# Reassigned PSUM banks for the support and edge products, with relaxed and reordered waits at the layer boundary and in the first attention tile's preparation

A Trainium2 kernel in raw Bass, reviewed for correctness before it was run.

## The reference

~~~python
import numpy as np
import jax
import jax.numpy as jnp
def _softmax(x, axis=-1):
    return jax.nn.softmax(x, axis=axis)
def _gelu(x):
    return jax.nn.gelu(x, approximate=True)
def _silu(x):
    return jax.nn.silu(x)
def _sigmoid(x):
    return jax.nn.sigmoid(x)
def _layernorm(x, axis=-1, eps=1e-05):
    m = jnp.mean(x, axis=axis, keepdims=True)
    v = jnp.var(x, axis=axis, keepdims=True)
    return (x - m) / jnp.sqrt(v + eps)
def _scatter_add(tgt, idx, src, axis=0):
    return tgt.at[idx].add(src)
def _segment_sum(src, seg, n):
    return jax.ops.segment_sum(src, seg, n)
kernel_name = 'mk_adj_preln_d2_adj_r2_e0e623'
def setup_inputs(seed: int=0):
    np.random.seed(seed)
    _w = jnp.asarray
    def _rec_inputs():
        import jax
        import jax.numpy as jnp
        _gk = jax.random.key(seed)
        x = -0.0005963 + 1.001 * jax.random.normal(jax.random.fold_in(_gk, 1), (3327, 256), jnp.float32)
        _w = (1.0 + jnp.arange(3327, dtype=jnp.float32)) ** (-0.5)
        _w = _w / _w.mean()
        _pij = jnp.clip(0.00240457 * _w[:, None] * _w[None, :], 0.0, 1.0)
        _a = jax.random.uniform(jax.random.fold_in(_gk, 2), (3327, 3327)) < _pij
        _af = _a.astype(jnp.float32)
        adj = _af
        return (x, adj)
    x, adj = _rec_inputs()
    def _L0_gnn_setup():
        import jax, jax.numpy as jnp
        import numpy as np
        N = 3072
        D_IN = 256
        D_OUT = 256
        DENSITY = 0.005
        key = jax.random.key(seed)
        ks = jax.random.split(key, 12)
        x = jax.random.normal(ks[0], (N, D_IN), dtype=jnp.float32)
        adj_a = (jax.random.uniform(ks[1], (N, N)) < DENSITY).astype(jnp.float32)
        adj_b = (jax.random.uniform(ks[2], (N, N)) < DENSITY).astype(jnp.float32)
        W_sa = jax.random.normal(ks[3], (D_IN, D_OUT), dtype=jnp.float32) * (1.414 / np.sqrt(D_IN + D_OUT))
        a_sa = jax.random.normal(ks[4], (1, 2 * D_OUT), dtype=jnp.float32) * (1.414 / np.sqrt(1 + 2 * D_OUT))
        stdv = 1.0 / np.sqrt(D_OUT)
        W_gcnb = jax.random.uniform(ks[5], (D_IN, D_OUT), minval=-stdv, maxval=stdv, dtype=jnp.float32)
        b_gcnb = jax.random.uniform(ks[6], (D_OUT,), minval=-stdv, maxval=stdv, dtype=jnp.float32)
        s = 1.0 / np.sqrt(2 * D_IN)
        Wa = jax.random.uniform(ks[7], (1, 2 * D_IN), minval=-s, maxval=s, dtype=jnp.float32)
        ba = jax.random.uniform(ks[8], (1,), minval=-s, maxval=s, dtype=jnp.float32)
        Wb = jax.random.uniform(ks[9], (1, 2 * D_IN), minval=-s, maxval=s, dtype=jnp.float32)
        bb = jax.random.uniform(ks[10], (1,), minval=-s, maxval=s, dtype=jnp.float32)
        return {'x': x, 'adj_a': adj_a, 'adj_b': adj_b, 'W_sa': W_sa, 'a_sa': a_sa, 'W_gcnb': W_gcnb, 'b_gcnb': b_gcnb, 'Wa': Wa, 'ba': ba, 'Wb': Wb, 'bb': bb}
    _L0_gnn_all = _L0_gnn_setup()
    _L0_gnn_in = {k: v for k, v in _L0_gnn_all.items() if k in ('W_sa', 'a_sa', 'W_gcnb', 'b_gcnb', 'Wa', 'ba', 'Wb', 'bb')}
    del _L0_gnn_all
    def _L1_gnn_setup():
        import jax, jax.numpy as jnp
        import numpy as np
        N = 4096
        D_IN = 256
        D_OUT = 256
        NEG_BIG = -9000000000000000.0
        key = jax.random.key(seed)
        kx, ka, kw, kb, kn, ke = jax.random.split(key, 6)
        x = jax.random.normal(kx, (N, D_IN), dtype=jnp.float32)
        adj = (jax.random.uniform(ka, (N, N)) > 0.9).astype(jnp.float32)
        stdv = 1.0 / np.sqrt(D_OUT)
        weight = jax.random.uniform(kw, (D_IN, D_OUT), minval=-stdv, maxval=stdv, dtype=jnp.float32)
        bias = jax.random.uniform(kb, (D_OUT,), minval=-stdv, maxval=stdv, dtype=jnp.float32)
        node_w = jax.random.uniform(kn, (D_IN, 1), minval=-1.0, maxval=1.0, dtype=jnp.float32)
        stdv_e = 1.0 / np.sqrt(D_IN)
        edge_w = jax.random.uniform(ke, (D_IN, D_IN), minval=-stdv_e, maxval=stdv_e, dtype=jnp.float32)
        return {'x': x, 'adj': adj, 'weight': weight, 'bias': bias, 'node_w': node_w, 'edge_w': edge_w}
    _L1_gnn_all = _L1_gnn_setup()
    _L1_gnn_in = {k: v for k, v in _L1_gnn_all.items() if k in ('weight', 'bias', 'node_w', 'edge_w')}
    del _L1_gnn_all
    return {'x': x, 'adj': adj, 'L0_gnn_W_sa': _L0_gnn_in['W_sa'], 'L0_gnn_a_sa': _L0_gnn_in['a_sa'], 'L0_gnn_W_gcnb': _L0_gnn_in['W_gcnb'], 'L0_gnn_b_gcnb': _L0_gnn_in['b_gcnb'], 'L0_gnn_Wa': _L0_gnn_in['Wa'], 'L0_gnn_ba': _L0_gnn_in['ba'], 'L0_gnn_Wb': _L0_gnn_in['Wb'], 'L0_gnn_bb': _L0_gnn_in['bb'], 'L1_gnn_weight': _L1_gnn_in['weight'], 'L1_gnn_bias': _L1_gnn_in['bias'], 'L1_gnn_node_w': _L1_gnn_in['node_w'], 'L1_gnn_edge_w': _L1_gnn_in['edge_w']}
def reference(x, adj, L0_gnn_W_sa, L0_gnn_a_sa, L0_gnn_W_gcnb, L0_gnn_b_gcnb, L0_gnn_Wa, L0_gnn_ba, L0_gnn_Wb, L0_gnn_bb, L1_gnn_weight, L1_gnn_bias, L1_gnn_node_w, L1_gnn_edge_w):
    import jax
    import jax.numpy as jnp
    def _L0_gnn_ref(x, adj_a, adj_b, W_sa, a_sa, W_gcnb, b_gcnb, Wa, ba, Wb, bb):
        import jax, jax.numpy as jnp
        import numpy as np
        N = 3072
        D_IN = 256
        D_OUT = 256
        DENSITY = 0.005
        type_sum_a = adj_a @ x
        type_sum_b = adj_b @ x
        attn_a = jax.nn.sigmoid(jnp.concatenate([type_sum_a, x], axis=1) @ Wa.T + ba)
        attn_b = jax.nn.sigmoid(jnp.concatenate([type_sum_b, x], axis=1) @ Wb.T + bb)
        h = x @ W_sa
        Hd = h.shape[1]
        s_left = h @ a_sa[0, :Hd]
        s_right = h @ a_sa[0, Hd:]
        scores = s_left[:, None] + s_right[None, :]
        e = jnp.where(adj_a != 0, jnp.exp(-jax.nn.leaky_relu(scores, 0.01)), 0.0)
        attn = e / (jnp.sum(e, axis=1, keepdims=True) + 1e-05)
        x_a = attn @ h
        x_b = adj_b @ (x @ W_gcnb) + b_gcnb
        return jax.nn.sigmoid(attn_a * x_a + attn_b * x_b)
    def _L1_gnn_ref(x, adj, weight, bias, node_w, edge_w):
        import jax, jax.numpy as jnp
        import numpy as np
        N = 4096
        D_IN = 256
        D_OUT = 256
        NEG_BIG = -9000000000000000.0
        node_att = jax.nn.softmax(x @ node_w, axis=0)
        h = x @ edge_w
        e = h @ h.T
        e = jnp.where(adj > 0, e, NEG_BIG)
        edge_att = jax.nn.softmax(e, axis=1)
        combined_att = node_att * edge_att
        support = x @ weight
        output = adj * combined_att @ support
        return output + bias
    h = jnp.maximum(_layernorm(x, axis=-1), 0.0)
    x = x + _L0_gnn_ref(h, adj, adj, L0_gnn_W_sa, L0_gnn_a_sa, L0_gnn_W_gcnb, L0_gnn_b_gcnb, L0_gnn_Wa, L0_gnn_ba, L0_gnn_Wb, L0_gnn_bb)
    h = jnp.maximum(_layernorm(x, axis=-1), 0.0)
    x = x + _L1_gnn_ref(h, adj, L1_gnn_weight, L1_gnn_bias, L1_gnn_node_w, L1_gnn_edge_w)
    return x
_drawn_inputs = setup_inputs
def setup_inputs(seed=0):
    import zlib
    import numpy as np
    out = dict(_drawn_inputs(seed))
    spreads = {}
    factors = {'L0_gnn_a_sa': 8.0,
     'L0_gnn_b_gcnb': 8.0,
     'L0_gnn_Wa': 4.339,
     'L1_gnn_weight': 8.0,
     'L1_gnn_node_w': 8.0,
     'L1_gnn_edge_w': 8.0}
    for name, (base, spread) in spreads.items():
        noise = np.random.default_rng([zlib.crc32(name.encode()), seed]).standard_normal(out[name].shape)
        drawn = base * np.exp(spread * noise) if base else spread * noise
        out[name] = jnp.asarray(drawn.astype(out[name].dtype))
    for name, factor in factors.items():
        out[name] = (out[name] * factor).astype(out[name].dtype)
    return out
~~~

## The kernel before

This version passed the check below.

Parts that the change does not touch are left out, as marked.

~~~python
from contextlib import ExitStack
import concourse.bass as bass
from concourse import mybir
from concourse.alu_op_type import AluOpType as ALU
ACT = mybir.ActivationFunctionType
F32, F16, BF16, U32, I32 = mybir.dt.float32, mybir.dt.float16, mybir.dt.bfloat16, mybir.dt.uint32, mybir.dt.int32
X, XY = mybir.AxisListType.X, mybir.AxisListType.XY
P = 128
BANK = 512
H_SCALE = 16.0
W_TOP = 64.0
OUT_SCALE = 1.0 / 16.0
UNSCALE = 1.0 / (H_SCALE * W_TOP * OUT_SCALE)
G_SCALE = 1024.0
MASKED = 1.0e30
LN_EXP_SCALE = 8.317766166719343
EPS_LN, EPS_ATT = 1e-5, 1e-5
RSQRT_BITS = 1597463007.0
SA, GC, ED, WT, ND, SM = 0, 256, 512, 768, 1024, 1025
WCOLS = 1032
GROUPS = [(SA, 256), (GC, 256), (ED, 256), (WT, 256), (ND, 1), (SM, 6)]
SPLITS = [(ND, 7), (GC, 256), (SA, 256), (ED, 512)]
G_SA, G_GC, G_ED, G_WT, G_ND, G_SM = range(6)
U_R, U_L = SM + 4, SM + 5
def build(nc, x, adj, W_sa, a_sa, W_gcnb, b_gcnb, Wa, ba, Wb, bb, weight, bias, node_w, edge_w, out):
    N, D = x.shape
    KC = D // P
    T = -(-N // P)
    NP = T * P
    TAIL = N - (T - 1) * P
    assert D == 256 and T % 2 == 0 and 0 < TAIL < P
    CHUNKS = [(c, min(BANK, NP - c)) for c in range(0, NP, BANK)]
    NCH = len(CHUNKS)
    CV = D + 2
    BPB = BANK // P
    GROUPS_T = [(g, min(2 * BPB, T - g)) for g in range(0, T, 2 * BPB)]
    NG = len(GROUPS_T)
    X_PARTS = [(0, 6), (6, 6), (12, 6), (18, T - 18)]
    W_LOADS = 11
    RB = 4
    LOOPED = (T - RB) // RB * RB
    SUP = 4
    assert NG == 4
    assert NCH == 7
    PAIRS = T // 2
    SB = 4
    assert PAIRS % 2 == 1 and PAIRS > 2 * SB
    with ExitStack() as ctx:
        def sb(name, shape, dt=F32):
            return ctx.enter_context(nc.sbuf_tensor(name, shape, dt))
        def sem(name):
            return ctx.enter_context(nc.semaphore(name))
# ... lines 53 to 111 left out
        chain_t = chain[:, :, :].rearrange("p b (t i) -> p b t i", i=P)
        run_max = slb[:, 0:BANK]
        wall = chain[:, 0, 0:KC * WCOLS].rearrange("p (k c) -> p k c", k=KC)
        arow = chain[:, 1, 0:2 * D].rearrange("p (q c) -> p q c", q=2)
        scrap = chain[:, 1, 2 * D:4 * D].rearrange("p (q c) -> p q c", q=2)
        smr = chain[0:6, 1, :]
        def col(n):
            return cvec[:, n:n + 1]
        srmin, nmx, nmx_all, gbias, zmax, zmax_all, zsum, zsum_all, zinv, l1scale, lnb, fac, lowest = map(col, range(13))
        adj_turned = nc.dram_tensor("adj_turned", [T, P, NP], F16, kind="Internal").ap()
        sl_row = nc.dram_tensor("sl_row", [1, NP], F32, kind="Internal").ap()
        tb = [ctx.enter_context(nc.psum_tensor(f"turn{k}", [P, BANK], F32)) for k in range(4)]
        acc_a = [ctx.enter_context(nc.psum_tensor(f"acc_a{b}", [P, BANK], F32)) for b in range(2)]
        acc_b = [ctx.enter_context(nc.psum_tensor(f"acc_b{b}", [P, BANK], F32)) for b in range(2)]
        sc_bank, mx_bank, bc_bank = tb, acc_a[0], acc_a[1]
        edge_bank = [[acc_a[0], acc_a[1]], [tb[2], tb[3]]]
        y_bank, v_bank = tb, acc_a + acc_b
        tb16 = [bank[:, :].bitcast(F16) for bank in tb]
        pad_zero = sem("pad_zero")
        x_loaded = [sem(f"x_loaded{n}") for n in range(len(X_PARTS))]
        cast_ok = sem("cast_ok")
        w_pow2 = sem("w_pow2")
        w_loaded, b_loaded = sem("w_loaded"), sem("b_loaded")
        adj_ready = [sem(f"adj_ready{b}") for b in range(2)]
        adj_pad = sem("adj_pad")
        ident_ok = sem("ident_ok")
        pool_sum = sem("pool_sum")
        u_ok = sem("u_ok")
        w_amax = sem("w_amax")
        w_scaled, w_hi, w_split = sem("w_scaled"), sem("w_hi"), sem("w_split")
        dve = sem("dve")
# ... lines 143 to 204 left out
        adj_rows = adj[:, :]
        def split_product(pe, psum, parts_l, parts_r, start=True, stop=True):
            n = len(parts_l[0])
            for i, (a, c) in enumerate((a, c) for k in range(n) for a, c in
# ... lines 209 to 218 left out
        def _(sp):
# ... lines 220 to 238 left out
            load(2, 0)
            sp.wait_ge(small_out, NCH)
            sp.dma_start(sl_row[:, :], smr[5:6, :]).then_inc(sl_stored, 16)
            sp.wait_ge(sl_stored, 16)
            sp.dma_start(slb[:, :], sl_row[0, :].partition_broadcast(P)).then_inc(slb_ok, 16)
            sp.wait_ge(cast_ok, 2)
            load(3, 1)
# ... lines 246 to 275 left out
        def _(pool):
# ... lines 277 to 305 left out
            def low(t, b, first):
                pool.wait_ge(num_hi, t + 1)
                if not first:
                    pool.wait_ge(v_done, t - 1)
                nc.gpsimd.tensor_tensor(num[:, b, 1], chain_t[:, b], num[:, b, 0], ALU.subtract).then_inc(num_lo, 1)
            cast(1, 1)
            low(0, 0, True)
# ... lines 313 to 321 left out
            def make_mask(par):
                pool.wait_ge(raw_loaded[par], 16)
                nc.gpsimd.tensor_scalar(mask_all[par], raw[par], MASKED, -MASKED, ALU.mult, ALU.add).then_inc(mb_ok, 1)
            make_mask(0)
            pool.wait_ge(z_ok, T)
            nc.gpsimd.affine_select(out=nodes[:, T - 1:T], in_=nodes[:, T - 1:T], compare_op=ALU.is_gt,
                                    fill=-MASKED, base=TAIL, pattern=[[0, 1]], channel_multiplier=-1).then_inc(pool_sum, 1)
            pool.wait_ge(zmax_in, 1)
            nc.gpsimd.partition_all_reduce(zmax_all, zmax, P, bass.bass_isa.ReduceOp.max).then_inc(pool_sum, 1)
            pool.wait_ge(zexp_ok, 1)
            nc.gpsimd.partition_all_reduce(zsum_all, zsum, P, bass.bass_isa.ReduceOp.add).then_inc(pool_sum, 1)
            def low(t, u, par):
                pool.wait_ge(expd, t + 1)
                nc.gpsimd.tensor_tensor(num[:, u, 1], scores[par][:, :, u, :], num[:, u, 0], ALU.subtract).then_inc(p_lo, 1)
            make_mask(1)
            for u in range(2):
# ... lines 338 to 346 left out
        def _(act):
# ... lines 348 to 359 left out
            def high(layer, t, b):
                act.wait_ge(hn_turned, T * layer + t + 1)
                nc.scalar.activation(rows_t[:, 0, :, bass.ds(t * P, P)],
                                     tb[b][:, 0:D].rearrange("p (k n) -> p k n", k=KC), ACT.Relu).then_inc(rows_hi, 1)
            def small_row(k, c, w):
                act.wait_ge(small_mm, k + 1)
                nc.scalar.activation(smr[:, bass.ds(c, w)], acc_a[0][0:6, 0:w], ACT.Copy, scale=fac[0:6]).then_inc(small_out, 1)
            for t in range(BPB):
                high(0, t, t % RB)
# ... lines 369 to 380 left out
            def y_high(t, b):
                act.wait_ge(y_mm, t + 1)
                nc.scalar.activation(y_hi[:, bass.ds(t, 1), 0:D].squeeze(), y_bank[b][:, 0:D], ACT.Copy,
                                     scale=OUT_SCALE).then_inc(y_hi_ok, 1)
            with act.Fori(0, T // RB * RB - RB + 1, RB) as t0:
                for b in range(RB):
# ... lines 387 to 389 left out
            act.wait_ge(g_ok, 1)
            nc.scalar.activation(gcol[:, :], sm[:, :, 4], ACT.Exp, bias=gbias, scale=-0.01).then_inc(gcol_ok, 1)
            nc.scalar.activation(eps_col[:, :], sm[:, :, 5], ACT.Exp, bias=gbias, scale=0.01).then_inc(gcol_ok, 1)
            act.wait_ge(gcol_ok, 3)
            def v_high(t, b):
                act.wait_ge(v_mm, t + 1)
                nc.scalar.activation(v_hi[:, bass.ds(t, 1), 0:D].squeeze(), v_bank[b][:, 0:D], ACT.Copy,
                                     scale=tmp_t[:, bass.ds(t, 1)]).then_inc(v_hi_ok, 1)
            def gate_tanh(t, b):
                act.wait_ge(gate_in, t + 1)
                nc.scalar.activation(tg[:, b, :], gates[:, b, :], ACT.Tanh, scale=0.5).then_inc(gate_out, 1)
            def mix_tanh(t, b):
                act.wait_ge(mix_in, t + 1)
                nc.scalar.activation(act_out[:, b, :], mix[:, b, :], ACT.Tanh, scale=0.5).then_inc(mix_out, 1)
            def expo(t, b):
                act.wait_ge(relu_ok, t + 1)
                nc.scalar.activation(chain[:, b, :], chain[:, b, :], ACT.Exp, scale=-0.99).then_inc(exp_ok, 1)
            def turned(t, b, g, early=False):
                act.wait_ge(turn_mm, NG * t + g + 1)
# ... lines 409 to 413 left out
                nc.scalar.activation(adj_t[:, b, m:m + n].rearrange("p t i -> p (t i)"), tb16[g][:, 0:n * P],
                                     ACT.Copy).then_inc(turn_out, 1)
            def numer_high(t, b, early=False):
                act.wait_ge(mask_ok, t + 1)
                if not early:
                    act.wait_ge(v_done, t - 1)
                nc.scalar.activation(num[:, b, 0], chain_t[:, b], ACT.Copy).then_inc(num_hi, 1)
            for t in range(RB):
                v_high(t, t)
            for g in range(NG):
                turned(0, 0, g, True)
            def v_highs(start, end):
                with act.Fori(start, end - RB + 1, RB) as t0:
                    for b in range(RB):
                        v_high(t0 + b, b)
            v_highs(RB, 5 * RB)
            expo(0, 0)
            v_highs(5 * RB, T // RB * RB)
            for t in range(T // RB * RB, T):
                v_high(t, t % RB)
            for g in range(NG):
                turned(1, 1, g, True)
            numer_high(0, 0, True)
            expo(1, 1)
            numer_high(1, 1, True)
            with act.Fori(2, T - 1, 2) as t0:
                for b in range(2):
                    t = t0 + b
                    gate_tanh(t - 2, b)
                    expo(t, b)
                    turned(t, b, 0)
                    turned(t, b, 1)
                    mix_tanh(t - 2, b)
                    turned(t, b, 2)
                    turned(t, b, 3)
                    numer_high(t, b)
            gate_tanh(T - 2, 0)
            mix_tanh(T - 2, 0)
            act.wait_ge(v_done, T - 1)
            for t in range(RB):
                high(1, t, t)
            gate_tanh(T - 1, 1)
            mix_tanh(T - 1, 1)
            def support_high(t, b):
                act.wait_ge(supp_mm, t + 1)
                nc.scalar.activation(nodes[:, bass.ds(t, 1)], acc_b[b][:, D:D + 1], ACT.Copy, scale=fac).then_inc(z_ok, 1)
                nc.scalar.activation(s_hi[:, bass.ds(t, 1), 0:D].squeeze(), acc_b[b][:, 0:D], ACT.Copy,
                                     scale=OUT_SCALE).then_inc(supp_hi, 1)
            act.wait_ge(fac_ok, 2)
            with act.Fori(RB, T // RB * RB - RB + 1, RB) as t0:
                for b in range(RB):
                    high(1, t0 + b, b)
                    support_high(t0 + b - SUP, (b - SUP) % 2)
            for t in range(T // RB * RB, T + SUP):
                if t < T:
                    high(1, t, t % RB)
                support_high(t - SUP, (t - SUP) % 2)
            def edge_high(k, c, w, par):
                for m in range(KC):
                    act.wait_ge(edge_mm, KC * k + m + 1)
                    nc.scalar.activation(eh_t[0][:, m, bass.ds(c, w)], edge_bank[par][m][:, 0:w], ACT.Copy,
                                         scale=OUT_SCALE).then_inc(edge_hi, 1)
            with act.Fori(0, NCH - 2, 2) as k0:
                for par in range(2):
                    edge_high(k0 + par, (k0 + par) * BANK, BANK, par)
            edge_high(NCH - 1, *CHUNKS[-1], 0)
            act.wait_ge(zneg_ok, 1)
            nc.scalar.activation(nodes[:, :], nodes[:, :], ACT.Exp, bias=zmax_all, accum_out=zsum).then_inc(zexp_ok, 1)
            def make_mask(q, par):
                act.wait_ge(raw_loaded[par], 8 * (q - par) + 16)
                nc.scalar.activation(mask_all[par], raw[par], ACT.Identity, bias=lowest, scale=MASKED).then_inc(mb_ok, 1)
            def numer(t, u, par, first=False):
                act.wait_ge(sub_ok, t + 1)
                if not first:
                    act.wait_ge(o_mm, t - 1)
                nc.scalar.activation(num[:, u, 0], scores[par][:, :, u, :], ACT.Exp, bias=lnb,
                                     scale=l1scale).then_inc(p_hi, 1)
                act.wait_ge(p_hi, t + 1)
                nc.scalar.activation(scores[par][:, :, u, :], scores[par][:, :, u, :], ACT.Exp, bias=lnb,
                                     scale=l1scale).then_inc(expd, 1)
            def store(t):
                act.wait_ge(o_ok, t + 1)
                act.dma_start(out[bass.ds(t * P, P), :], xres[:, bass.ds(t, 1), :].squeeze()).then_inc(stored, 16)
            def pair(p, par, first=False, masks_left=True):
                numer(2 * p, 0, par, first)
# ... lines 499 to 516 left out
        def _(vec):
            count = [0]
            def step(ins):
                count[0] += 1
                ins.then_inc(dve, 1)
                vec.wait_ge(dve, count[0])
            def free(ins):
                count[0] += 1
                ins.then_inc(dve, 1)
            v = nc.vector
            v.memset(xres[96:P, T - 1, :], 0.0).then_inc(pad_zero, 1)
# ... lines 528 to 530 left out
            def x_stats(n):
                t, m = X_PARTS[n]
                vec.wait_ge(x_loaded[n], 16 if n + 1 < len(X_PARTS) else 32)
                for b in range(m):
                    v.bn_stats(stats[:, t + b, :], xres[:, t + b, :]).then_inc(st_ok, 1)
# ... lines 536 to 538 left out
            for k in range(KC):
                for q, c in ((1, U_R), (0, U_L)):
                    v.tensor_tensor_reduce(out=scrap[:, q], in0=wall[:, k, SA:SA + D], in1=arow[:, q, :], scale=1.0,
                                           scalar=0.0, op0=ALU.mult, op1=ALU.add, accum_out=wall[:, k, c:c + 1]).then_inc(u_ok, 1)
                vec.wait_ge(u_ok, 2 * (k + 1))
            for g, (c, w) in enumerate(GROUPS):
# ... lines 545 to 570 left out
            def norm(layer, t, b, first=False):
                if not first:
                    vec.wait_ge(hn_turned, T * layer + t - RB + 1)
                v.tensor_scalar(hn[layer][:, b, :], xres[:, bass.ds(t, 1), :].squeeze(), rstd[:, bass.ds(t, 1)],
                                shift[:, bass.ds(t, 1)], ALU.mult, ALU.add).then_inc(hn_done, 1)
            def rows_low(layer, t, b):
                vec.wait_ge(rows_hi, T * layer + t + 1)
                v.scalar_tensor_tensor(out=rows_t[:, 1, :, bass.ds(t * P, P)],
                                       in0=tb[b][:, 0:D].rearrange("p (k n) -> p k n", k=KC), scalar=0.0,
                                       in1=rows_t[:, 0, :, bass.ds(t * P, P)], op0=ALU.max,
                                       op1=ALU.subtract).then_inc(rows_lo, 1)
            vec.wait_ge(st_ok, T)
            norm_stats(0, T)
# ... lines 584 to 589 left out
            step(v.tensor_scalar(wscale[:, :], wscale[:, :], W_TOP, None, ALU.mult))
            v.nop().then_inc(w_pow2, 1)
            step(v.tensor_scalar(unsc[:, :], pow2[:, :], UNSCALE, None, ALU.mult))
            step(v.tensor_tensor(l1scale, unsc[:, G_ED:G_ED + 1], unsc[:, G_ED:G_ED + 1], ALU.mult))
            step(v.tensor_scalar(fac, unsc[:, G_SM:G_SM + 1], OUT_SCALE, None, ALU.mult))
            v.nop().then_inc(fac_ok, 1)
            with vec.Fori(0, LOOPED - RB + 1, RB) as t0:
                for b in range(RB):
# ... lines 598 to 606 left out
            step(v.tensor_scalar(nmx, srmin, -1.0, None, ALU.mult))
            v.nop().then_inc(nmx_ok, 1)
            def y_low(t, b):
                vec.wait_ge(y_hi_ok, t + 1)
                v.scalar_tensor_tensor(out=y_lo[:, bass.ds(t, 1), 0:D].squeeze(), in0=y_bank[b][:, 0:D],
                                       scalar=OUT_SCALE, in1=y_hi[:, bass.ds(t, 1), 0:D].squeeze(),
                                       op0=ALU.mult, op1=ALU.subtract).then_inc(y_lo_ok, 1)
            with vec.Fori(0, T // RB * RB - RB + 1, RB) as t0:
                for b in range(RB):
                    y_low(t0 + b, b)
            for t in range(T // RB * RB, T):
                y_low(t, t % RB)
            vec.wait_ge(pool_sum, 2)
            step(v.tensor_scalar(gbias, nmx_all, -0.01, None, ALU.mult))
            v.nop().then_inc(g_ok, 1)
            step(v.tensor_copy(srt[:, :], sm[:, :, 4]))
            step(v.tensor_scalar(sm[:, :, 0:2], sm[:, :, 0:2], wscale[:, G_SM:G_SM + 1], None, ALU.mult))
            step(v.tensor_copy(y_hi[:, :, D:D + 2], sm[:, :, 0:2]))
            step(v.tensor_tensor(y_lo[:, :, D:D + 2], sm[:, :, 0:2], y_hi[:, :, D:D + 2], ALU.subtract))
            v.nop().then_inc(cols_ok, 1)
            vec.wait_ge(gcol_ok, 2)
            step(v.tensor_scalar(tmp_t[:, :], gcol[:, :], OUT_SCALE, None, ALU.mult))
            v.nop().then_inc(gcol_ok, 1)
            def sums(t, b):
                v.tensor_tensor(chain_t[:, b], slb[:, bass.ds(t * P, P)].unsqueeze(1).broadcast_to([P, T, P]),
                                srt[:, :].unsqueeze(2).broadcast_to([P, T, P]), ALU.add).then_inc(sum_ok, 1)
            def relu(t, b):
                vec.wait_ge(sum_ok, t + 1)
                v.tensor_scalar(chain[:, b, :], chain[:, b, :], 0.0, None, ALU.max).then_inc(relu_ok, 1)
            def v_low(t, b):
                vec.wait_ge(v_hi_ok, t + 1)
                v.scalar_tensor_tensor(out=v_lo[:, bass.ds(t, 1), 0:D].squeeze(), in0=v_bank[b][:, 0:D],
                                       scalar=tmp_t[:, bass.ds(t, 1)], in1=v_hi[:, bass.ds(t, 1), 0:D].squeeze(),
                                       op0=ALU.mult, op1=ALU.subtract).then_inc(v_lo_ok, 1)
            def v_lows(start, end):
                with vec.Fori(start, end - RB + 1, RB) as t0:
                    for b in range(RB):
                        v_low(t0 + b, b)
            v_lows(0, 2 * RB)
            vec.wait_ge(slb_ok, 16)
            vec.wait_ge(w_split, len(SPLITS))
            sums(0, 0)
            v_lows(2 * RB, 4 * RB)
            relu(0, 0)
            v_lows(4 * RB, T // RB * RB)
            for t in range(T // RB * RB, T):
                v_low(t, t % RB)
            FIN = 9
            def finish_a(t, b):
                vec.wait_ge(v_done, t + 1)
                v.scalar_tensor_tensor(out=gates[:, b, :], in0=acc_a[b][:, D:D + 2], scalar=unsc[:, G_SM:G_SM + 1],
                                       in1=rab[:, bass.ds(t, 1), :].squeeze(), op0=ALU.mult, op1=ALU.add).then_inc(gate_in, 1)
                v.tensor_scalar(den[:, b, 0:1], acc_b[b][:, D:D + 1], eps_col[:, bass.ds(t, 1)], None,
                                ALU.add).then_inc(fin, 1)
                v.scalar_tensor_tensor(out=mix[:, b, :], in0=acc_a[b][:, 0:D], scalar=unsc[:, G_GC:G_GC + 1],
                                       in1=bg[:, :], op0=ALU.mult, op1=ALU.add).then_inc(fin, 1)
                vec.wait_ge(fin, FIN * t + 1)
                v.reciprocal(den[:, b, 1:2], den[:, b, 0:1]).then_inc(fin, 1)
            def finish_b(t, b):
                vec.wait_ge(gate_out, t + 1)
                v.tensor_scalar(tg[:, b, :], tg[:, b, :], 0.5, 0.5, ALU.mult, ALU.add).then_inc(fin, 1)
                vec.wait_ge(fin, FIN * t + 4)
                v.tensor_scalar(den[:, b, 2:3], tg[:, b, 0:1], den[:, b, 1:2], fac, ALU.mult, ALU.mult).then_inc(fin, 1)
                v.tensor_scalar(mix[:, b, :], mix[:, b, :], tg[:, b, 1:2], None, ALU.mult).then_inc(fin, 1)
                vec.wait_ge(fin, FIN * t + 6)
                v.scalar_tensor_tensor(out=mix[:, b, :], in0=acc_b[b][:, 0:D], scalar=den[:, b, 2:3],
                                       in1=mix[:, b, :], op0=ALU.mult, op1=ALU.add).then_inc(mix_in, 1)
            def finish_c(t, b):
                vec.wait_ge(mix_out, t + 1)
                v.tensor_scalar(act_out[:, b, :], act_out[:, b, :], 0.5, 0.5, ALU.mult, ALU.add).then_inc(fin, 1)
                vec.wait_ge(fin, FIN * t + 7)
                xt = xres[:, bass.ds(t, 1), :].squeeze()
                v.tensor_tensor(xt, act_out[:, b, :], xt, ALU.add).then_inc(fin, 1)
                vec.wait_ge(fin, FIN * t + 8)
                v.bn_stats(stats[:, bass.ds(t, 1), :].squeeze(), xt).then_inc(fin, 1)
            def attend(t, b, early=False):
                if not early:
# ... lines 684 to 694 left out
                vec.wait_ge(turn_out, NG * (t + 1))
                v.tensor_tensor(chain_t[:, b], chain_t[:, b], adj_t[:, b], ALU.mult).then_inc(mask_ok, 1)
            def columns():
                step(v.tensor_scalar(gcol[:, :], gcol[:, :], G_SCALE, None, ALU.mult))
                step(v.tensor_copy(v_hi[:, :, D], gcol[:, :]))
                step(v.tensor_tensor(v_lo[:, :, D], gcol[:, :], v_hi[:, :, D], ALU.subtract))
                v.nop().then_inc(cols_ok, 1)
            attend(0, 0, True)
            vec.wait_ge(b_loaded, 16 * 4)
# ... lines 704 to 717 left out
            finish_c(T - 2, 0)
            for t in range(RB, 2 * RB):
                norm(1, t, t % RB)
            vec.wait_ge(v_done, T)
            for t in range(RB):
                rows_low(1, t, t)
            finish_a(T - 1, 1)
            finish_b(T - 1, 1)
            finish_c(T - 1, 1)
            step(v.tensor_scalar(fac, unsc[:, G_ND:G_ND + 1], OUT_SCALE, None, ALU.mult))
            v.nop().then_inc(fac_ok, 1)
            v.memset(s_hi[:, :, D:CV], 1.0).then_inc(ones_ok, 1)
            v.memset(s_lo[:, :, D:CV], 0.0).then_inc(ones_ok, 1)
            def support_low(t, b):
                vec.wait_ge(supp_hi, t + 1)
                v.scalar_tensor_tensor(out=s_lo[:, bass.ds(t, 1), 0:D].squeeze(), in0=acc_b[b][:, 0:D],
                                       scalar=OUT_SCALE, in1=s_hi[:, bass.ds(t, 1), 0:D].squeeze(),
                                       op0=ALU.mult, op1=ALU.subtract).then_inc(supp_lo, 1)
            def rows_and_support(start, end):
                with vec.Fori(start, end - RB + 1, RB) as t0:
                    for b in range(RB):
                        rows_low(1, t0 + b, b)
                        norm(1, t0 + b + RB, b)
                        support_low(t0 + b - SUP, (b - SUP) % 2)
            rows_and_support(RB, 2 * RB)
            vec.wait_ge(fin, FIN * T)
            steps = norm_steps(T - 2, T)
            for t in range(2 * RB, 4 * RB):
                rows_low(1, t, t % RB)
                norm(1, t + RB, t % RB)
                next(steps, None)
# ... lines 749 to 758 left out
            def edge_low(k, c, w, par):
                for m in range(KC):
                    vec.wait_ge(edge_hi, KC * k + m + 1)
                    v.scalar_tensor_tensor(out=eh_t[1][:, m, bass.ds(c, w)], in0=edge_bank[par][m][:, 0:w],
                                           scalar=OUT_SCALE, in1=eh_t[0][:, m, bass.ds(c, w)], op0=ALU.mult,
                                           op1=ALU.subtract).then_inc(edge_lo, 1)
            with vec.Fori(0, NCH - 2, 2) as k0:
                for par in range(2):
# ... lines 767 to 769 left out
            step(v.tensor_reduce(zmax, nodes[:, :], X, ALU.max))
            v.nop().then_inc(zmax_in, 1)
            vec.wait_ge(pool_sum, 4)
            step(v.tensor_scalar(zmax_all, zmax_all, -1.0, None, ALU.mult))
            v.nop().then_inc(zneg_ok, 1)
            vec.wait_ge(pool_sum, 5)
            step(v.reciprocal(zinv, zsum_all))
            step(v.tensor_scalar(nodes[:, :], nodes[:, :], zinv, unsc[:, G_WT:G_WT + 1], ALU.mult, ALU.mult))
            F1 = 3
            def scan(p, par, c, first=False):
# ... lines 780 to 784 left out
                v.tensor_tensor(scores[par][:, 2 * c:2 * c + 2],
                                sc_bank[c % SB][:, :].rearrange("p (m u i) -> p m u i", u=2, i=P),
                                masks[par][:, 2 * c:2 * c + 2], ALU.add).then_inc(scan_ok, 1)
            def top(p, par):
                vec.wait_ge(mxt_mm, p + 1)
                v.tensor_reduce(negm[:, par, :], mx_bank[:, :].rearrange("p (u n) -> p u n", u=2), X, ALU.max,
                                negate=True).then_inc(negm_ok, 1)
            def off(p, par, u):
                vec.wait_ge(bc_mm, p + 1)
                v.tensor_tensor(scores[par][:, :, u, :], scores[par][:, :, u, :],
                                bc_bank[:, u * P:(u + 1) * P].unsqueeze(1).broadcast_to([P, T, P]), ALU.add).then_inc(sub_ok, 1)
            def biggest(p, par, c, first=False):
                vec.wait_ge(scan_ok, PAIRS * p + c + 1)
# ... lines 798 to 801 left out
                chunk = [scores[par][:, 2 * n:2 * n + 2].rearrange("p m u i -> p (m u i)") for n in (0, c)]
                v.tensor_tensor(run_max, chunk[0] if c == 1 else run_max, chunk[1], ALU.max).then_inc(mx_ok, 1)
            def keep(par, u):
                v.tensor_scalar(den[:, u, 3:4], negm[:, par, u:u + 1], 0.5 * MASKED, None, ALU.is_lt).then_inc(keep_ok, 1)
            def finish(t, b):
                vec.wait_ge(o_mm, t + 1)
                v.reciprocal(den[:, b, 0:1], acc_b[b][:, D:D + 1]).then_inc(fin1, 1)
                vec.wait_ge(fin1, F1 * t + 1)
                vec.wait_ge(keep_ok, t + 1)
# ... lines 811 to 814 left out
                v.scalar_tensor_tensor(out=mix[:, b, :], in0=acc_b[b][:, 0:D], scalar=den[:, b, 1:2], in1=xt,
                                       op0=ALU.mult, op1=ALU.add).then_inc(fin1, 1)
                vec.wait_ge(fin1, F1 * t + 3)
                v.tensor_tensor(xt, mix[:, b, :], bw[:, :], ALU.add).then_inc(o_ok, 1)
            def pair(p, par, first=False, last=False):
                for c in range(PAIRS):
# ... lines 821 to 855 left out
        def _(pe):
            pe.wait_ge(ident_ok, 3)
            def lhs(t):
                return [[rows_t[:, q, k, bass.ds(t * P, P)] for k in range(KC)] for q in range(2)]
            def wcols(c, w):
                return [[m[:, k, c:c + w] for k in range(KC)] for m in (whi, wlo)]
            def row_turn(layer, t, b, first=False):
# ... lines 863 to 868 left out
            def small_rows(k, c, w, first=False):
# ... lines 870 to 872 left out
                split_product(pe, acc_a[0][0:6, 0:w], wcols(SM, 6),
                              [[rows_t[:, q, j, bass.ds(c, w)] for j in range(KC)] for q in range(2)]).then_inc(small_mm, 1)
            for t in range(BPB):
                row_turn(0, t, t % RB, t < RB)
# ... lines 877 to 888 left out
            def project(t, bank, c, done, read, first=False):
                if not first:
                    pe.wait_ge(read, t - RB + 1)
                split_product(pe, bank[:, 0:D], lhs(t), wcols(c, D)).then_inc(done, 1)
            def project_rest(banks, c, done, read):
                with pe.Fori(RB, T // RB * RB - RB + 1, RB) as t0:
# ... lines 895 to 899 left out
            for t in range(RB):
                project(t, y_bank[t], GC, y_mm, y_lo_ok, True)
            pe.wait_ge(small_out, NCH)
            for t in range(T):
                tr = nc.tensor.transpose(acc_b[0][:, t * 8:t * 8 + 6], smr[:, t * P:(t + 1) * P], ident[0:6, 0:6])
# ... lines 905 to 939 left out
            def tile0(t, b, last=False):
                pe.wait_ge(mix_in, t - 1)
                for g in range(NG):
                    if not last:
# ... lines 944 to 953 left out
            for g in range(NG):
                turn(1, g)
            pe.wait_ge(cols_ok, 1)
            pe.wait_ge(v_lo_ok, T)
            for b in range(2):
                for g in range(NG):
                    gather(b, b, g)
            pe.wait_ge(cols_ok, 2)
            attend(0, 0)
            for g in range(NG):
                turn(2, g)
            attend(1, 1)
            with pe.Fori(2, T - 3, 2) as t0:
                for b in range(2):
                    tile0(t0 + b, b)
            tile0(T - 2, 0)
            tile0(T - 1, 1, last=True)
            def support(t, b, first=False):
                pe.wait_ge(rows_lo, T + t + 1)
                if not first:
                    pe.wait_ge(supp_lo, t - 1)
                split_product(pe, acc_b[b][:, 0:D + 1], lhs(t), wcols(WT, D + 1)).then_inc(supp_mm, 1)
            for t in range(RB, 2 * RB):
                row_turn(1, t, t % RB)
            pe.wait_ge(w_split, len(SPLITS))
            pe.wait_ge(mix_in, T)
            for t in range(RB):
                support(t, t % 2, t < 2)
            with pe.Fori(2 * RB, T // RB * RB - RB + 1, RB) as t0:
                for b in range(RB):
                    row_turn(1, t0 + b, b)
                    support(t0 + b - RB, b % 2)
            for t in range(T // RB * RB, T + RB):
                if t < T:
                    row_turn(1, t, t % RB)
                support(t - RB, t % 2)
            def edge(k, c, w, par, first=False):
                for m in range(KC):
                    if not first:
                        pe.wait_ge(edge_lo, KC * (k - 2) + m + 1)
                    split_product(pe, edge_bank[par][m][:, 0:w], wcols(ED + m * P, P),
                                  [[rows_t[:, q, j, bass.ds(c, w)] for j in range(KC)] for q in range(2)]).then_inc(edge_mm, 1)
            edge(0, 0, BANK, 0, first=True)
            edge(1, BANK, BANK, 1, first=True)
            with pe.Fori(2, NCH - 2, 2) as k0:
                for par in range(2):
                    edge(k0 + par, (k0 + par) * BANK, BANK, par)
            edge(NCH - 1, *CHUNKS[-1], 0)
            pe.wait_ge(edge_lo, KC * NCH)
            pe.wait_ge(supp_lo, T)
            pe.wait_ge(ones_ok, 2)
            def score(p, c, first=False):
                if c >= SB or not first:
                    pe.wait_ge(scan_ok, PAIRS * p + c - SB + 1 if c >= SB else PAIRS * p - PAIRS + max(range(c, PAIRS, SB)) + 1)
                for n in range(2):
                    m = 2 * c + n
                    mm = split_product(pe, sc_bank[c % SB][:, n * 2 * P:(n + 1) * 2 * P],
                                       [[eh_t[q][:, j, m * P:(m + 1) * P] for j in range(KC)] for q in range(2)],
                                       [[eh_t[q][:, j, bass.ds(p * 2 * P, 2 * P)] for j in range(KC)] for q in range(2)])
                mm.then_inc(sc_mm, 1)
            def turn_max(p, first=False):
                pe.wait_ge(mx_ok, (PAIRS - 1) * (p + 1))
                if not first:
                    pe.wait_ge(negm_ok, p)
                for n in range(2):
                    for u in range(2):
# ... lines 1020 to 1030 left out
            ROW_STEPS = [(0, s, m) for m in range(T) for s in (s_hi, s_lo)] + [(1, s_hi, m) for m in range(T)]
# ... lines 1032 to 1048 left out
            def pair(p, par, first=False, second=False, last=False):
                for c in range(PAIRS):
                    if not last:
                        score(p + 1, c)
                    a, z = 12 * c, 12 * (c + 1)
                    if a < 3 * T and not first:
                        rows_out(p - 1, 1, a, min(z, 3 * T), second)
                    if c == 0:
                        turn_max(p, first)
                    if c == 1:
                        spread_max(p, par, first)
                    if z > 3 * T and not last:
                        rows_out(p, 0, max(a - 3 * T, 0), z - 3 * T, first)
            F1 = 3
            for c in range(PAIRS):
                score(0, c, True)
            pair(0, 0, first=True)
            pair(1, 1, second=True)
            with pe.Fori(2, PAIRS - 2, 2) as p0:
                for n in range(2):
                    pair(p0 + n, n)
            pair(PAIRS - 1, 0, last=True)
            rows_out(PAIRS - 1, 0, 0, 2 * T)
            rows_out(PAIRS - 1, 1, 0, 2 * T)
            rows_out(PAIRS - 1, 0, 2 * T, 3 * T)
            rows_out(PAIRS - 1, 1, 2 * T, 3 * T, final=True)
_INS = ['x', 'adj', 'L0_gnn_W_sa', 'L0_gnn_a_sa', 'L0_gnn_W_gcnb', 'L0_gnn_b_gcnb', 'L0_gnn_Wa', 'L0_gnn_ba',
        'L0_gnn_Wb', 'L0_gnn_bb', 'L1_gnn_weight', 'L1_gnn_bias', 'L1_gnn_node_w', 'L1_gnn_edge_w']
def kernel(**inputs):
    import numpy as _np
    import concourse.bacc as _bacc
    from concourse import mybir as _mybir
# ... lines 1081 to 1083 left out
    for name in _INS:
        a = _np.ascontiguousarray(inputs[name])
        arrays[f"in_{name}"] = a
        args.append(nc.dram_tensor(f"in_{name}", a.shape, _mybir.dt.from_np(a.dtype), kind="ExternalInput").ap())
    out = nc.dram_tensor("out_x", inputs['x'].shape, _mybir.dt.float32, kind="ExternalOutput").ap()
# ... lines 1089 to 1092 left out
~~~

## The change

The change shortens two serial stretches. The support product moves to `acc_a[0]` and `acc_b[0]`, so the tensor engine can start it while the last attention tile still occupies `acc_a[1]` and `acc_b[1]`. The edge banks leave `tb[0]` and `tb[1]` free, so the first two score chunks need only the first edge chunk. In the first layer, the column preparation moves behind the first V evacuations, the first score sum is split into two halves, and the first exponential follows all V copies.

~~~diff
--- before.py
+++ after.py
@@ -123,9 +123,10 @@
         tb = [ctx.enter_context(nc.psum_tensor(f"turn{k}", [P, BANK], F32)) for k in range(4)]
         acc_a = [ctx.enter_context(nc.psum_tensor(f"acc_a{b}", [P, BANK], F32)) for b in range(2)]
         acc_b = [ctx.enter_context(nc.psum_tensor(f"acc_b{b}", [P, BANK], F32)) for b in range(2)]
         sc_bank, mx_bank, bc_bank = tb, acc_a[0], acc_a[1]
-        edge_bank = [[acc_a[0], acc_a[1]], [tb[2], tb[3]]]
+        edge_bank = [[tb[2], tb[3]], [acc_a[0], acc_a[1]]]
+        supp_bank = [acc_a[0], acc_b[0]]
         y_bank, v_bank = tb, acc_a + acc_b
         tb16 = [bank[:, :].bitcast(F16) for bank in tb]
         pad_zero = sem("pad_zero")
         x_loaded = [sem(f"x_loaded{n}") for n in range(len(X_PARTS))]
@@ -425,13 +426,12 @@
             def v_highs(start, end):
                 with act.Fori(start, end - RB + 1, RB) as t0:
                     for b in range(RB):
                         v_high(t0 + b, b)
-            v_highs(RB, 5 * RB)
-            expo(0, 0)
-            v_highs(5 * RB, T // RB * RB)
+            v_highs(RB, T // RB * RB)
             for t in range(T // RB * RB, T):
                 v_high(t, t % RB)
+            expo(0, 0)
             for g in range(NG):
                 turned(1, 1, g, True)
             numer_high(0, 0, True)
             expo(1, 1)
@@ -455,10 +455,10 @@
             gate_tanh(T - 1, 1)
             mix_tanh(T - 1, 1)
             def support_high(t, b):
                 act.wait_ge(supp_mm, t + 1)
-                nc.scalar.activation(nodes[:, bass.ds(t, 1)], acc_b[b][:, D:D + 1], ACT.Copy, scale=fac).then_inc(z_ok, 1)
-                nc.scalar.activation(s_hi[:, bass.ds(t, 1), 0:D].squeeze(), acc_b[b][:, 0:D], ACT.Copy,
+                nc.scalar.activation(nodes[:, bass.ds(t, 1)], supp_bank[b][:, D:D + 1], ACT.Copy, scale=fac).then_inc(z_ok, 1)
+                nc.scalar.activation(s_hi[:, bass.ds(t, 1), 0:D].squeeze(), supp_bank[b][:, 0:D], ACT.Copy,
                                      scale=OUT_SCALE).then_inc(supp_hi, 1)
             act.wait_ge(fac_ok, 2)
             with act.Fori(RB, T // RB * RB - RB + 1, RB) as t0:
                 for b in range(RB):
@@ -618,19 +618,16 @@
                 y_low(t, t % RB)
             vec.wait_ge(pool_sum, 2)
             step(v.tensor_scalar(gbias, nmx_all, -0.01, None, ALU.mult))
             v.nop().then_inc(g_ok, 1)
-            step(v.tensor_copy(srt[:, :], sm[:, :, 4]))
-            step(v.tensor_scalar(sm[:, :, 0:2], sm[:, :, 0:2], wscale[:, G_SM:G_SM + 1], None, ALU.mult))
-            step(v.tensor_copy(y_hi[:, :, D:D + 2], sm[:, :, 0:2]))
-            step(v.tensor_tensor(y_lo[:, :, D:D + 2], sm[:, :, 0:2], y_hi[:, :, D:D + 2], ALU.subtract))
-            v.nop().then_inc(cols_ok, 1)
             vec.wait_ge(gcol_ok, 2)
             step(v.tensor_scalar(tmp_t[:, :], gcol[:, :], OUT_SCALE, None, ALU.mult))
             v.nop().then_inc(gcol_ok, 1)
-            def sums(t, b):
-                v.tensor_tensor(chain_t[:, b], slb[:, bass.ds(t * P, P)].unsqueeze(1).broadcast_to([P, T, P]),
-                                srt[:, :].unsqueeze(2).broadcast_to([P, T, P]), ALU.add).then_inc(sum_ok, 1)
+            def sums(t, b, m=0, n=T):
+                ins = v.tensor_tensor(chain_t[:, b, m:m + n], slb[:, bass.ds(t * P, P)].unsqueeze(1).broadcast_to([P, n, P]),
+                                      srt[:, m:m + n].unsqueeze(2).broadcast_to([P, n, P]), ALU.add)
+                if m + n == T:
+                    ins.then_inc(sum_ok, 1)
             def relu(t, b):
                 vec.wait_ge(sum_ok, t + 1)
                 v.tensor_scalar(chain[:, b, :], chain[:, b, :], 0.0, None, ALU.max).then_inc(relu_ok, 1)
             def v_low(t, b):
@@ -642,14 +639,22 @@
                 with vec.Fori(start, end - RB + 1, RB) as t0:
                     for b in range(RB):
                         v_low(t0 + b, b)
             v_lows(0, 2 * RB)
+            step(v.tensor_copy(srt[:, :], sm[:, :, 4]))
+            step(v.tensor_scalar(sm[:, :, 0:2], sm[:, :, 0:2], wscale[:, G_SM:G_SM + 1], None, ALU.mult))
+            step(v.tensor_copy(y_hi[:, :, D:D + 2], sm[:, :, 0:2]))
+            step(v.tensor_tensor(y_lo[:, :, D:D + 2], sm[:, :, 0:2], y_hi[:, :, D:D + 2], ALU.subtract))
+            v.nop().then_inc(cols_ok, 1)
+            v_lows(2 * RB, 3 * RB)
             vec.wait_ge(slb_ok, 16)
             vec.wait_ge(w_split, len(SPLITS))
-            sums(0, 0)
-            v_lows(2 * RB, 4 * RB)
+            sums(0, 0, 0, T // 2)
+            v_lows(3 * RB, 4 * RB)
+            sums(0, 0, T // 2, T // 2)
+            v_lows(4 * RB, 5 * RB)
             relu(0, 0)
-            v_lows(4 * RB, T // RB * RB)
+            v_lows(5 * RB, T // RB * RB)
             for t in range(T // RB * RB, T):
                 v_low(t, t % RB)
             FIN = 9
             def finish_a(t, b):
@@ -729,9 +734,9 @@
             v.memset(s_hi[:, :, D:CV], 1.0).then_inc(ones_ok, 1)
             v.memset(s_lo[:, :, D:CV], 0.0).then_inc(ones_ok, 1)
             def support_low(t, b):
                 vec.wait_ge(supp_hi, t + 1)
-                v.scalar_tensor_tensor(out=s_lo[:, bass.ds(t, 1), 0:D].squeeze(), in0=acc_b[b][:, 0:D],
+                v.scalar_tensor_tensor(out=s_lo[:, bass.ds(t, 1), 0:D].squeeze(), in0=supp_bank[b][:, 0:D],
                                        scalar=OUT_SCALE, in1=s_hi[:, bass.ds(t, 1), 0:D].squeeze(),
                                        op0=ALU.mult, op1=ALU.subtract).then_inc(supp_lo, 1)
             def rows_and_support(start, end):
                 with vec.Fori(start, end - RB + 1, RB) as t0:
@@ -971,13 +976,13 @@
             def support(t, b, first=False):
                 pe.wait_ge(rows_lo, T + t + 1)
                 if not first:
                     pe.wait_ge(supp_lo, t - 1)
-                split_product(pe, acc_b[b][:, 0:D + 1], lhs(t), wcols(WT, D + 1)).then_inc(supp_mm, 1)
+                split_product(pe, supp_bank[b][:, 0:D + 1], lhs(t), wcols(WT, D + 1)).then_inc(supp_mm, 1)
             for t in range(RB, 2 * RB):
                 row_turn(1, t, t % RB)
             pe.wait_ge(w_split, len(SPLITS))
-            pe.wait_ge(mix_in, T)
+            pe.wait_ge(mix_in, T - 1)
             for t in range(RB):
                 support(t, t % 2, t < 2)
             with pe.Fori(2 * RB, T // RB * RB - RB + 1, RB) as t0:
                 for b in range(RB):
@@ -993,16 +998,15 @@
                         pe.wait_ge(edge_lo, KC * (k - 2) + m + 1)
                     split_product(pe, edge_bank[par][m][:, 0:w], wcols(ED + m * P, P),
                                   [[rows_t[:, q, j, bass.ds(c, w)] for j in range(KC)] for q in range(2)]).then_inc(edge_mm, 1)
             edge(0, 0, BANK, 0, first=True)
+            pe.wait_ge(supp_lo, T)
+            pe.wait_ge(mix_in, T)
             edge(1, BANK, BANK, 1, first=True)
             with pe.Fori(2, NCH - 2, 2) as k0:
                 for par in range(2):
                     edge(k0 + par, (k0 + par) * BANK, BANK, par)
             edge(NCH - 1, *CHUNKS[-1], 0)
-            pe.wait_ge(edge_lo, KC * NCH)
-            pe.wait_ge(supp_lo, T)
-            pe.wait_ge(ones_ok, 2)
             def score(p, c, first=False):
                 if c >= SB or not first:
                     pe.wait_ge(scan_ok, PAIRS * p + c - SB + 1 if c >= SB else PAIRS * p - PAIRS + max(range(c, PAIRS, SB)) + 1)
                 for n in range(2):
@@ -1060,9 +1064,11 @@
                     if z > 3 * T and not last:
                         rows_out(p, 0, max(a - 3 * T, 0), z - 3 * T, first)
             F1 = 3
             for c in range(PAIRS):
+                pe.wait_ge(edge_lo, KC if c < 2 else KC * NCH)
                 score(0, c, True)
+            pe.wait_ge(ones_ok, 2)
             pair(0, 0, first=True)
             pair(1, 1, second=True)
             with pe.Fori(2, PAIRS - 2, 2) as p0:
                 for n in range(2):
~~~

## The check

The check is the build for the chip, then a run in the instruction-level simulator with its race detector on. The run must end, and the outputs must be finite and agree with the reference within bounds. The ways it can end:

A. it passes
B. a data race: two accesses to the same memory (SBUF, PSUM or DRAM) that nothing orders, a PSUM bank conflict among them
C. a semaphore race: a wait that different increments can meet, or an increment or clear that is not ordered with a wait and can change what the wait sees
D. deadlock or hang: instructions wait on each other for ever, whether the build finds the cycle, the simulator stops, or the run times out
E. NaN or inf turns up in an output or on the way
F. wrong values: finite, but they differ from the reference by more than the check allows
G. a read of memory that was never written or still holds another tile's data, or an access out of bounds
H. the build refuses the kernel: no space, an operand or instruction that the hardware rules do not allow, or a check of the builder such as low-precision accumulation
I. the chip stops the program with an error

## The review, before the run

Sizes: N=3327 gives T=26, PAIRS=13, NCH=7, KC=2, RB=SB=SUP=4, and `T // RB * RB` is 24.

**Support banks.** The wait is now `pe.wait_ge(mix_in, T - 1)`, so tiles 0..24 have passed `finish_b`.
- Tile 24 has b=0. Its `acc_b[0]` read carries the `mix_in` increment. Its `acc_a[0]` reads in `finish_a` are earlier and covered by `gate_out` and the `fin` waits.
- Tile 25 reads only `acc_a[1]` and `acc_b[1]`, so support(0) and support(1) share no bank with it.
- Reuse two tiles later waits `supp_lo` at t-1, meaning `support_low(0..t-2)` are done.
- `support`, `support_high` and `support_low` all use `supp_bank` with matching parity, since (b - 4) % 2 = b % 2.

**Edge banks.** Edge 0 now writes `tb[2]` and `tb[3]` with no wait of its own. The preceding support(25) waits `rows_lo` ≥ T+26 = 2T, so every layer-1 read of `tb` is over and `rows_t` is complete.
- Edge 1 writes `acc_a[0]` (last used by support 24) and `acc_a[1]` (last used by tile 25). The new waits `supp_lo` T and `mix_in` T cover both.
- Edges 2..6 wait `edge_lo` at KC*(k-2)+m+1, which matches the bank of the same parity and m.
- ACT and DVE index the same `edge_bank`.
- Waiting for `supp_lo` T before edge 1 makes no cycle. Support 25 has been issued, and its evacuation needs nothing from edge 1.

**Early scores.** For c=0 and 1 the wait is `edge_lo` ≥ 2.
- These chunks write `tb[0]` and `tb[1]`, which no edge uses.
- They read `eh_t` columns 0..511 on the left and 0..255 on the right, all inside edge chunk 0.
- `edge_low` waits for `edge_hi`, so both `eh_t[0]` and `eh_t[1]` are ready.
- For c≥2 the wait is 14, so the last reads of `tb[2]` and `tb[3]` (edge 6) and all columns are complete. From c=4 on, `scan_ok` still guards bank reuse.
- `mx_bank` and `bc_bank` are next touched in `pair`, after `edge_lo` 14. `rows_out` uses `acc_b` after `supp_lo` T, `mix_in` T and `ones_ok` 2.

**DVE reorder.** The V ranges are 0–8, 8–12, 12–16, 16–20, 20–24, then the tail 24 and 25, each covered once. One-trip loops already exist in `rows_and_support(RB, 2 * RB)`.
- `srt` is written with `step` before any `sums`.
- `sm[:, :, 4]` is not changed by the scaling of columns 0:2, and ACT's reads of `sm` are done by `gcol_ok` 2.
- `cols_ok` still reaches 1 before `columns()` brings it to 2. The visible PE wait on it follows turn(1) and precedes the gathers, and `v_lows(0, 2 * RB)` does not need it.
- The `step` counts stay in program order, because the loops contain no `step`.
- Both halves of `sums` follow the `w_split` wait that frees `wall`, which lies in `chain[:, 0]`.

**ACT reorder.** `expo(0, 0)` waits `relu_ok` 1. DVE reaches `relu(0, 0)` after V tile 19, and ACT copies all V tiles first. Nothing in V waits for the exponential, so there is no cycle.

**Least trusted place.** The first half, `sums(0, 0, 0, T // 2)`, increments nothing, and `relu` waits only for the second half through `sum_ok`. DVE is a strict FIFO, and the Trainium skill's VectorE page says the next operation does not start until the pipe empties. Eight `v_low` instructions and the second half lie between the write and the read, and the wait is on a later instruction of the same engine. The PE code already relies on the same reasoning: `score` increments only after its second product, yet DVE reads both. The default call has m+n = T, so later tiles still signal once each.

**Numerics and shapes.** Arithmetic is unchanged. 13+13 covers all 26 row blocks, and the broadcasts use n. The support output of 257 fp32 columns and the edge output of 512 fit one bank.

Chances: A 85%, B 6%, C 1%, D 3%, E 1%, F 2%, G 1%, H 1%, I 0%.

Forecast: A.

## The result

The version passed the check.

## An earlier try

An earlier version of this change failed with a data race:

~~~text
PsumBankConflict: PSUM bank conflict (core 0): PE WRITE(turn2) and the earlier Activation READ(turn2) both use PSUM bank 2, partitions 0-31, and nothing orders them: the earlier instruction is Activation instruction #397 and engine PE is only synchronized with Activation instructions through #396. Two engines may not access one 2048-byte PSUM bank within the same 32-partition quadrant at the same time, reads included and whether or not their bytes overlap (here partitions 0-127 on Activation and 0-127 on PE): the bank is one single-ported RAM per partition and the hardware does not arbitrate. On trn2 the NEFF runs to completion and NRT reports TRAINIUM_NC_ERROR_TYPE_PSUM_COLLISION (NRT_EXEC_COMPLETED_WITH_ERR, code 1004), a colliding read can return corrupted data and a colliding Activation or DVE write is mostly dropped; measured for every pairing of a PE write, an Activation read or write and a DVE read or write in one block, clean across quadrants and across banks. Order the two with a semaphore wait, or put them on different banks. (neuron-cc's scheduler fences such pairs, in a pass concourse does not run; Tile serializes the accesses to each PSUM bank.)
[cut]
~~~

From that version to this one:

~~~diff
--- before.py
+++ after.py
@@ -1059,19 +1059,19 @@
                         rows_out(p - 1, 1, a, min(z, 3 * T), second)
                     if c == 0:
                         turn_max(p, first)
                     if c == 1:
                         spread_max(p, par, first)
                     if z > 3 * T and not last:
                         rows_out(p, 0, max(a - 3 * T, 0), z - 3 * T, first)
             F1 = 3
             for c in range(PAIRS):
-                pe.wait_ge(edge_lo, KC * ((2 * c + 1) // BPB + 1) if c else KC * (NCH - 1))
+                pe.wait_ge(edge_lo, KC if c < 2 else KC * NCH)
                 score(0, c, True)
             pe.wait_ge(ones_ok, 2)
             pair(0, 0, first=True)
             pair(1, 1, second=True)
             with pe.Fori(2, PAIRS - 2, 2) as p0:
                 for n in range(2):
                     pair(p0 + n, n)
             pair(PAIRS - 1, 0, last=True)
             rows_out(PAIRS - 1, 0, 0, 2 * T)
~~~

## Which parts matter

Each of these was run through the same check:

- the change without its part at lines 459 to 626 (from `nc.scalar.activation(nodes[:, bass.ds(t, 1)], acc_b[b][:, D:D + 1], AC`) of the kernel before: failed with a data race ("PsumBankConflict: PSUM bank conflict (core 0): Activation READ(acc_b0) and the earlier PE WRITE(acc_b0) both use PSUM bank 6, partitions 0-31, and nothing orders them: the earlier instruction is PE instruction #4516 and engine Activation is only synchronized with PE instructions through #4510. Two engines may not access one 2048-byte PSUM bank within the same 32-partition quadrant at the same time, reads included and whether or not their bytes overlap (here partitions 0-127 on PE and 0-127 on Activation): the bank is one single-ported RAM per partition a")
- the change without its part at lines 979 to 997 (from `pe.wait_ge(mix_in, T)`) of the kernel before: failed with a data race ("PsumBankConflict: PSUM bank conflict (core 0): PE WRITE(acc_a0) and the earlier Activation READ(acc_a0) both use PSUM bank 4, partitions 0-31, and nothing orders them: the earlier instruction is Activation instruction #382 and engine PE is only synchronized with Activation instructions through #380. Two engines may not access one 2048-byte PSUM bank within the same 32-partition quadrant at the same time, reads included and whether or not their bytes overlap (here partitions 0-127 on Activation and 0-127 on PE): the bank is one single-ported RAM per parti")
- the change without its part at lines 1002 to 1065 (from `pe.wait_ge(edge_lo, KC * NCH)`) of the kernel before: passed the check

## Why

**Scores into `tb` while edges drain.** `edge_bank` puts even-numbered edges on `tb[2]` and `tb[3]`. The last edge is number 6, so its evacuations bring `edge_lo` to 13 and 14. Score chunk 2 writes `sc_bank[2]`, which is `tb[2]`, and chunk 3 writes `tb[3]`. `pe.wait_ge(edge_lo, KC if c < 2 else KC * NCH)` asks for 14 there, and each `edge_low` first waits for `edge_hi`, so the ScalarE read is ordered as well.

The earlier try shows the slip. Its formula gave 12 for c=0, 2 for c=1 and 4 for c=2. The 12 covers edges 0 to 5. On `tb[2]`, edges 0, 2 and 4 stand at counts 1, 5 and 9, so only edge 6 was open. The tool named exactly that bank, PE WRITE(turn2) against an Activation read. From c=1 on the formula counted the columns a score reads and missed the bank it writes.

For c=0 and 1 the count of 2 is enough. Those chunks use `tb[0]` and `tb[1]`, which no edge touches, and read `eh_t` columns 0 to 511. PE has in fact already waited for 9 before the first product of edge 6 and for 10 before the second. The run without the part at lines 1002 to 1065 also passed, so the early scores are optional for correctness.

**Edge 1 after the supports.** Edge 1 starts on `acc_a[0]`, last used by support 24. Support 25 had waited only for `supp_lo` 24, which covers tiles 0 to 23. The added `pe.wait_ge(supp_lo, T)` covers 24 and 25.

The run without the part at lines 979 to 997 failed on this bank, PE WRITE(acc_a0) against Activation instruction #382, with PE synchronized through #380. After tile 23, ScalarE has two bank reads for tile 24, which fits the gap of two. That run kept the old `mix_in` wait, so it decides for `supp_lo` and leaves the relaxed `mix_in` count untested.

**Supports starting early.** `pe.wait_ge(mix_in, T - 1)` passes after `finish_b(24)`. Tile 25 then holds only `acc_a[1]` and `acc_b[1]`, while supports 0 and 1 write `acc_a[0]` and `acc_b[0]`. Support 2 waits for `support_low(0)`, which stands after `finish_c(T - 1, 1)`. That step waits for `mix_out` T, so from support 2 on tile 25 is finished. By the same chain, the added `mix_in` T before edge 1 looks redundant. Keeping the old parity banks with the relaxed count would put support 1 on `acc_b[1]` while tile 25 may still read it (not run).

**Producer and readers agree.** PE, ScalarE and VectorE all index `supp_bank[b]`. The run without the part at lines 459 to 626 put ScalarE back on `acc_b` (and also put the column preparation back at its old place, beside the moved copy). Even tiles were then read from `acc_b[0]`, where PE writes odd tiles, and the detector reported that pair.

**VectorE reorder.** The V ranges 0–8, 8–12, 12–16, 16–20, 20–24 and the tail cover every tile once. `relu(0, 0)` needs V tiles 0 to 19, and ScalarE copies all of them before `expo(0, 0)`, so no cycle arises. Placing the exponential before the copies of tiles 16 to 19 would make ScalarE and VectorE wait on each other (not run). The two halves of `sums` cover 13 + 13 of 26 blocks, the build asserts an even T, and only the half with `m + n == T` signals.

**Not settled.** No run isolates the split sum, the moved column preparation or the relaxed `mix_in` count. The two passing runs cover them only together.

## On a chip

The pass leaves open whether the unsignalled first half of `sums` is always visible to `relu` on silicon. The VectorE page of the Trainium skill measured a same-engine read directly after a write as stale, and found one intervening operation enough to remove it. Here several `v_low` operations and the second half intervene, but no chip run of this kernel is shown.

## The review in hindsight

The forecast was right. The deciding step was to give each wait a bank as well as a column range: "For c≥2 the wait is 14, so the last reads of `tb[2]` and `tb[3]` (edge 6) and all columns are complete." That is the exact point where the earlier try failed. The line on edge 1, "The new waits `supp_lo` T and `mix_in` T cover both", matches, for `supp_lo`, the run that failed on `acc_a[0]` without those waits; that run still had the old `mix_in` wait earlier.

One argument is flawed. For the split sum the review cited that "the next operation does not start until the pipe empties". The same page says this drain is a start gap and no fence for data. The sounder ground was also in the review: the intervening operations and a wait on a later instruction. The comparison with two PE products is weak, since it concerns another engine. The review also did not notice that the `edge_lo` count of 2 is already met by PE's own wait for 10.

## What to carry to other kernels

When a wait is relaxed so that work can start early, derive its count at least twice: once from the data the work reads and once from the last user of the bank it overwrites. Wait for no less than the larger if both are counts of one semaphore, and for both if they are not. For chunk 2 the earlier try here took its count from the columns and raced on `tb[2]`. When a product moves to another bank, move every reader with it and recheck the next user of both banks. Two of the runs with a part left out failed on exactly these two points.
